# A change to a kernel

A Trainium2 kernel in raw Bass. Each change is traced through the code before it is run; then its result is given, and at the end why.

## The inputs

From the reference program:

~~~python
kernel_name = 'mk_recurrent_d1_jaxref_r8_6d21a3'
_drawn_inputs = setup_inputs
def setup_inputs(seed: int=0):
    np.random.seed(seed)
    _w = jnp.asarray
    def _L0_attn_setup():
        import math
        import jax, jax.numpy as jnp
        import numpy as np
        D_MODEL = 128
        N_HEADS = 16
        D_K = D_MODEL // N_HEADS
        THETA = 10000.0
        def _rope(t, cos, sin):
            B, H, S, d = t.shape
            tp = t.reshape(B, H, S, d // 2, 2)
            even, odd = (tp[..., 0], tp[..., 1])
            r_even = even * cos - odd * sin
            r_odd = even * sin + odd * cos
            return jnp.stack([r_even, r_odd], axis=-1).reshape(B, H, S, d)
        key = jax.random.key(seed)
        k1, k2, k3 = jax.random.split(key, 3)
        B, S = (2, 256)
        x = jax.random.normal(k1, (B, S, D_MODEL), dtype=jnp.float32)
        std_qkv = math.sqrt(2.0 / (D_MODEL + 3 * D_MODEL))
        std_out = math.sqrt(2.0 / (D_MODEL + D_MODEL))
        w_qkv = jnp.clip(jax.random.normal(k2, (3 * D_MODEL, D_MODEL), dtype=jnp.float32) * std_qkv, -3 * std_qkv, 3 * std_qkv)
        b_qkv = jnp.zeros((3 * D_MODEL,), dtype=jnp.float32)
        w_out = jnp.clip(jax.random.normal(k3, (D_MODEL, D_MODEL), dtype=jnp.float32) * std_out, -3 * std_out, 3 * std_out)
        b_out = jnp.zeros((D_MODEL,), dtype=jnp.float32)
        return {'x': x, 'w_qkv': w_qkv, 'b_qkv': b_qkv, 'w_out': w_out, 'b_out': b_out}
    _L0_attn_in = _L0_attn_setup()
    def _L0_ffn_setup():
        import jax, jax.numpy as jnp
        import numpy as np
        EPS = 1e-05
        def _quantize(W):
            gamma = jnp.mean(jnp.abs(W))
            return jnp.clip(jnp.round(W / (gamma + EPS)), -1.0, 1.0)
        key = jax.random.key(seed)
        k_x, k_w1, k_b1, k_w2, k_b2 = jax.random.split(key, 5)
        n_embd = 128
        d_ff = 4 * n_embd
        B, S = (4, 512)
        bound1 = 1.0 / np.sqrt(n_embd)
        bound2 = 1.0 / np.sqrt(d_ff)
        x = jax.random.normal(k_x, (B, S, n_embd), dtype=jnp.float32)
        W1 = jax.random.uniform(k_w1, (d_ff, n_embd), jnp.float32, -bound1, bound1)
        b1 = jax.random.uniform(k_b1, (d_ff,), jnp.float32, -bound1, bound1)
        W2 = jax.random.uniform(k_w2, (n_embd, d_ff), jnp.float32, -bound2, bound2)
        b2 = jax.random.uniform(k_b2, (n_embd,), jnp.float32, -bound2, bound2)
        return {'x': x, 'W1': W1, 'b1': b1, 'W2': W2, 'b2': b2}
    _L0_ffn_in = _L0_ffn_setup()
    _d = {'L0_attn_x': _L0_attn_in['x'], 'L0_attn_w_qkv': _L0_attn_in['w_qkv'], 'L0_attn_b_qkv': _L0_attn_in['b_qkv'], 'L0_attn_w_out': _L0_attn_in['w_out'], 'L0_attn_b_out': _L0_attn_in['b_out'], 'L0_ffn_W1': _L0_ffn_in['W1'], 'L0_ffn_b1': _L0_ffn_in['b1'], 'L0_ffn_W2': _L0_ffn_in['W2'], 'L0_ffn_b2': _L0_ffn_in['b2']}
    _x0 = _d['L0_attn_x']
    _d['L0_attn_x'] = jax.random.normal(jax.random.fold_in(jax.random.key(seed), 1), (16, 256, 128), dtype=_x0.dtype)
    del _x0
    return _d
def setup_inputs(seed=0):
    import zlib
    import numpy as np
    out = dict(_drawn_inputs(seed))
    spreads = {'L0_attn_b_qkv': (0.0, 0.1), 'L0_attn_b_out': (0.0, 0.1)}
    factors = {'L0_ffn_b1': 8.0, 'L0_ffn_b2': 200.0}
    for name, (base, spread) in spreads.items():
        noise = np.random.default_rng([zlib.crc32(name.encode()), seed]).standard_normal(out[name].shape)
        drawn = base * np.exp(spread * noise) if base else spread * noise
        out[name] = jnp.asarray(drawn.astype(out[name].dtype))
    for name, factor in factors.items():
        out[name] = (out[name] * factor).astype(out[name].dtype)
    return out
~~~

## The kernel

This version passes the check below. Parts that the changes do not touch are left out, as marked.

~~~python
from contextlib import ExitStack
import concourse.bass as bass
from concourse import mybir
F32 = mybir.dt.float32
BF16 = mybir.dt.bfloat16
F16 = mybir.dt.float16
ALU = mybir.AluOpType
ACT = mybir.ActivationFunctionType
AX_X = mybir.AxisListType.X
P = 128
DK = 8
QUAD = 32
LN_EPS = 1e-5
Q_EPS = 1e-5
SUM_EPS = 1e-8
MASKED = -1e30
PARTS = 3
ROWS = DK * PARTS * PARTS
SHIFT_ROWS = ROWS + PARTS
AHEAD = 4
STEPS = 12
PASS1 = 16
PASS2 = 33
def attention_ffn_gate(nc, x, w_qkv_t, b_qkv_all, w_out_t, b_out_col, w1_t, w1_rows, b1_cols,
                       w2_t, w2_rows, b2_col, ident_in, mask_in, rope_in, out):
    B, S, D = x.shape
    T = S // P
    H = D // DK
    F = w1_t.shape[1]
    FB = F // P
    G = H // 4
    SCALE = float(DK) ** -0.5
    NT = B * T
    HEADW = DK + 1
    assert T == 2 and D == P and G == 4 and FB == 4 and 3 * G == STEPS
    UNITS = [(g, kb, qb) for g in range(G) for kb, qb in ((0, 0), (0, 1), (1, 1))]
    NU = len(UNITS)
    with ExitStack() as ctx:
        def sb(name, shape, dt=F32):
            return ctx.enter_context(nc.sbuf_tensor(name, shape, dt))
        def sem(name):
            return ctx.enter_context(nc.semaphore(name))
# ... lines 43 to 50 left out
        wout = sb("wout", [P, D])
        bout = sb("bout", [P, 1])
# ... lines 53 to 63 left out
        w2q = sb("w2q", [P, FB, D])
# ... lines 65 to 70 left out
        xnT = sb("xnT", [P, 2, S])
# ... lines 72 to 86 left out
        mT = sb("mT", [PARTS * H, S], BF16)
        probs = sb("probs", [P, NU, 4, P])
        oT = sb("oT", [P, G, S])
        lsum = sb("lsum", [P, T, H])
        linv = sb("linv", [P, T, H])
        onorm = sb("onorm", [P, T, D])
        onT = sb("onT", [P, S])
        hT = sb("hT", [P, FB, S])
        zh = sb("zh", [P, S])
        th = sb("th", [P, S])
        gT = sb("gT", [P, AHEAD, S])
        sg = sb("sg", [P, S])
        res = sb("res", [P, 2, T, D])
        s1 = ctx.enter_context(nc.psum_tensor("s1", [P, 2, 512], F32))
        s2 = ctx.enter_context(nc.psum_tensor("s2", [P, 2, 512], F32))
        pv = ctx.enter_context(nc.psum_tensor("pv", [P, 2, 512], F32))
        misc = ctx.enter_context(nc.psum_tensor("misc", [P, 2, 512], F32))
# ... lines 104 to 108 left out
        shifts_loaded = sem("shifts_loaded")
# ... lines 110 to 122 left out
        xnT_ready = sem("xnT_ready")
        xnT_hi_ready = sem("xnT_hi_ready")
        xnT_lo_ready = sem("xnT_lo_ready")
        qkv_ps = sem("qkv_ps")
        qk_ready = sem("qk_ready")
        v_ready = sem("v_ready")
# ... lines 129 to 135 left out
        part_lo = sem("part_lo")
        partsT_ps = sem("partsT_ps")
        partsT_ready = sem("partsT_ready")
# ... lines 139 to 141 left out
        mT_ps = sem("mT_ps")
        mT_ready = sem("mT_ready")
# ... lines 144 to 149 left out
        o_ps = sem("o_ps")
        sum_ready = sem("sum_ready")
        onorm_ready = sem("onorm_ready")
        onT_ps = sem("onT_ps")
        onT_ready = sem("onT_ready")
        h_ps = sem("h_ps")
        h_ready = sem("h_ready")
        z_ps = sem("z_ps")
        zh_ready = sem("zh_ready")
        tanh_ready = sem("tanh_ready")
        g_ready = sem("g_ready")
        s_ps = sem("s_ps")
        sg_ready = sem("sg_ready")
        sgT_ps = sem("sgT_ps")
        res_ready = sem("res_ready")
        JOBS = [
            (0, "xnT", [(xnT_ready, 1, 1), (xnT_hi_ready, 1, 1)]),
            (1, "qkv0", [(qk_ready, 2, 1), (v_ready, 2, 1)]),
            (49, "o0", [(onorm_ready, 1, 1)]),
            (49, "o1", [(onorm_ready, 1, 1)]),
            (51, "onT", [(onT_ready, 1, 1)]),
            (3, "qkv1", [(qk_ready, 2, 2), (v_ready, 2, 2)]),
            (52, "proj", [(sg_ready, 1, 1)]),
            (40, "h1", [(h_ready, FB, 4)]),
            (29, "shift", [(mT_ready, 1, 1)]),
            (54, "back", [(res_ready, 1, 1)]),
            (42, "z", [(zh_ready, 1, 1)]),
            (33, "h0", [(h_ready, FB, 2)]),
            (10, "partsq", [(partsT_ready, 2, 1)]),
            (10, "partsk", [(partsT_ready, 2, 2)]),
        ]
        assert all(a[0] % STEPS <= b[0] % STEPS for a, b in zip(JOBS, JOBS[1:]))
        BANK = {name: n % 2 for n, (_, name, _) in enumerate(JOBS)}
        assert (BANK["o0"], BANK["o1"]) == (0, 1)
        NJ = len(JOBS)
        def at_step(table, step, t, known):
            for row in table:
                lag = row[0] // STEPS
                if row[0] % STEPS == step and 0 <= known - lag < B:
                    yield t - lag, known - lag, row
        def iterations(eng, body):
            for t in range(AHEAD):
                body(t, t)
            with eng.Fori(AHEAD, B - AHEAD + 1, AHEAD) as t0:
                for j in range(AHEAD):
                    body(t0 + j, AHEAD + j)
            for t in range(B, B + AHEAD):
                body(t, t)
        FIRST_PASS = [(PASS1 + u, u) for u in range(NU)]
        SECOND_PASS = [(PASS2 + u, u) for u in range(NU)]
        scratch = nc.dram_tensor("scratch", [2, 2, PARTS, D, S], BF16, kind="Internal").ap()
        block = ctx.enter_context(nc.Block())
        @block.sync
        def _(sp):
            half = NT // 2
            xt = x.rearrange("b (i p) d -> p (b i) d", p=P)
            sp.dma_start(xs[:, 0:half, :], xt[:, 0:half, :]).then_inc(x_loaded[0], 16)
            for dst, src in ((ident, ident_in), (mask, mask_in), (rope, rope_in)):
                sp.dma_start(dst[:], src).then_inc(consts_loaded, 16)
            for dst, src in ((wqkv, w_qkv_t), (bqkv, b_qkv_all), (wout, w_out_t), (bout, b_out_col),
                             (w1, w1_t), (w1n, w1_rows), (w2, w2_t), (w2n, w2_rows), (b1, b1_cols),
# ... lines 211 to 213 left out
            sp.wait_ge(stack_ones, 1)
            def spread(b, kb, side):
                sp.wait_ge(partsT_ready, 2 * b + side + 1)
                sp.dma_start(scratch[kb % 2, side].rearrange("c p s -> p c s"), partsT[:, side, :, :]
                             ).then_inc(spread_out[side], 16)
            def stack(b, kb, side):
                sp.wait_ge(spread_out[side], 16 * (b + 1))
                if side == 0:
                    src = scratch[kb % 2, 0].rearrange("c (d h) s -> (c d) (h s)", d=DK)
# ... lines 223 to 226 left out
                for n in range(PARTS):
                    rows = slice(DK * PARTS * n, DK * PARTS * (n + 1))
                    sp.dma_start(kstack[rows, kb % AHEAD, :, :].rearrange("p h s -> p (h s)"),
                                 scratch[kb % 2, 1].rearrange("c (d h) s -> d c (h s)", d=DK)
                                 ).then_inc(stacks_loaded[kb % 2], 16)
            def shift(b, kb):
                sp.wait_ge(mT_ready, b + 1)
                for c in range(PARTS):
                    sp.dma_start(qstack[ROWS + c:ROWS + c + 1, kb % AHEAD, :, :],
                                 mT[H * c:H * (c + 1), :]).then_inc(shifts_loaded, 16)
            def store(b, kb):
                sp.wait_ge(res_ready, b + 1)
                sp.dma_start(out[bass.ds(b, 1), :, :].rearrange("o (i p) d -> p (o i) d", p=P),
                             res[:, kb % 2, :, :]).then_inc(stored[kb % 2], 16)
            WORK = [(29, shift), (55, store), (10, spread, 0), (11, spread, 1), (11, stack, 0), (11, stack, 1)]
            def iteration(t, known):
                for step in range(STEPS):
                    for b, kb, (_, what, *args) in at_step(WORK, step, t, known):
                        what(b, kb, *args)
            iterations(sp, iteration)
            for s in stored:
                sp.wait_ge(s, 16 * B // 2)
        @block.tensor
        def _(pe):
            pe.wait_ge(abs_ready, 3)
            nc.tensor.matmul(misc[:, 0, 0:2], ones[:, :], wabs[:, :], start=True, stop=True).then_inc(gamma_sum, 1)
            pe.wait_ge(weights_ready, 2)
            pe.wait_ge(consts_ready, 2)
            pe.wait_ge(pv_zeroed, 1)
            pe.wait_ge(weights_loaded, 160)
            def job_bank(n, t, known):
                for back in range(2, 4 * NJ, 2):
                    m, it = (n - back) % NJ, (n - back) // NJ
                    lag = JOBS[m][0] // STEPS
                    if 0 <= known + it - lag < B:
                        for s, per, at in JOBS[m][2]:
                            pe.wait_ge(s, per * (t + it - lag) + at)
                        return
            def job(n, t, known, name, b, kb):
                bank = misc[:, BANK[name], :]
                job_bank(n, t, known)
                buf = kb % AHEAD
                if name == "xnT":
                    pe.wait_ge(xn_ready, 2 * b + 2)
                    for i in range(T):
                        mm = nc.tensor.transpose(bank[:, P * i:P * (i + 1)], xn[:, i, :], ident[:, :])
                    mm.then_inc(xnT_ps, 1)
                elif name in ("qkv0", "qkv1"):
                    i = int(name[-1])
                    pe.wait_ge(xnT_ready, b + 1)
                    nc.tensor.matmul(bank[:, 0:3 * D], xnT[:, kb % 2, P * i:P * (i + 1)], wqkv[:, :],
                                     start=True, stop=True).then_inc(qkv_ps, 1)
                elif name in ("partsq", "partsk"):
                    side = name == "partsk"
                    pe.wait_ge(part_lo, b + 1)
                    dst = bank.bitcast(BF16).rearrange("p (c s) -> p c s", s=S)
                    for c in range(PARTS):
                        for i in range(T):
                            mm = nc.tensor.transpose(dst[:, c, P * i:P * (i + 1)], parts[:, c, i, int(side), :],
                                                     ident_bf[:, :])
                    mm.then_inc(partsT_ps, 1)
                elif name == "shift":
                    pe.wait_ge(shift_step, 4 * b + 4)
                    dst = bank.bitcast(BF16)
                    for i in range(T):
                        mm = nc.tensor.transpose(dst[:, P * i:P * (i + 1)],
                                                 mparts[:, i, :, :].rearrange("p c h -> p (c h)"), ident_bf[:, :])
                    mm.then_inc(mT_ps, 1)
                elif name in ("h0", "h1"):
                    pe.wait_ge(xnT_lo_ready, b + 1)
                    pe.wait_ge(xnT_hi_ready, b + 1)
                    for f in range(2):
                        w = w1q[:, P * (2 * int(name[-1]) + f):P * (2 * int(name[-1]) + f + 1)]
                        for k, part in enumerate((xnT_hi, xnT_lo)):
                            mm = nc.tensor.matmul(bank[:, S * f:S * (f + 1)], w, part[:, buf, :],
                                                  start=k == 0, stop=k == 1)
                    mm.then_inc(h_ps, 1)
                elif name == "z":
                    pe.wait_ge(h_ready, FB * b + FB)
                    for f in range(FB // 2):
                        nc.tensor.matmul(bank[:, 0:S], w2q[:, f, :], hT[:, f, :], start=f == 0, stop=False)
                elif name in ("o0", "o1"):
                    i = int(name[-1])
                    pe.wait_ge(oT_ready, G * b + G)
                    for g in range(G):
                        mm = nc.tensor.transpose(bank[:, P * g:P * (g + 1)], oT[:, g, P * i:P * (i + 1)], ident[:, :])
                    mm.then_inc(o_ps, 1)
                elif name == "onT":
                    pe.wait_ge(onorm_ready, b + 1)
                    for i in range(T):
                        mm = nc.tensor.transpose(bank[:, P * i:P * (i + 1)], onorm[:, i, :], ident[:, :])
                    mm.then_inc(onT_ps, 1)
                elif name == "proj":
                    pe.wait_ge(onT_ready, b + 1)
                    nc.tensor.matmul(bank[:, 0:S], wout[:, :], onT[:, :], start=True, stop=True).then_inc(s_ps, 1)
                elif name == "back":
                    pe.wait_ge(sg_ready, b + 1)
                    for i in range(T):
                        mm = nc.tensor.transpose(bank[:, P * i:P * (i + 1)], sg[:, P * i:P * (i + 1)], ident[:, :])
                    mm.then_inc(sgT_ps, 1)
            def z_rest(b, kb):
                for f in range(FB // 2, FB):
                    mm = nc.tensor.matmul(misc[:, BANK["z"], 0:S], w2q[:, f, :], hT[:, f, :], start=False, stop=f == FB - 1)
                mm.then_inc(z_ps, 1)
            def pass1(b, kb, u):
                g, key, query = UNITS[u]
                if u == 0:
                    pe.wait_ge(stacks_loaded[kb % 2], 16 * (1 + PARTS) // 2 * (b - kb % 2) + 16 * (1 + PARTS))
                if kb > 0 or u >= 2:
                    pe.wait_ge(max_ready, NU * b + u - 1)
                bank = s1[:, u % 2, :]
                diagonal = key == query
                if diagonal:
                    nc.tensor.matmul(bank.rearrange("p (h k) -> p h k", h=4), ident_bf[:, :],
                                     mask_bf[:, :].unsqueeze(1).broadcast_to([P, 4, P]), start=True, stop=False)
                for j in range(4):
                    h = 4 * g + j
                    mm = nc.tensor.matmul(bank[:, P * j:P * (j + 1)],
                                          qstack[0:ROWS, kb % AHEAD, h, P * query:P * (query + 1)],
                                          kstack[0:ROWS, kb % AHEAD, h, P * key:P * (key + 1)],
                                          start=not diagonal, stop=not diagonal or j == 3)
                mm.then_inc(s1_ps, 1)
            def pass2(b, kb, u):
                g, key, query = UNITS[u]
                if u == 0:
                    pe.wait_ge(shifts_loaded, 16 * PARTS * (b + 1))
                if kb > 0 or u >= 2:
                    pe.wait_ge(exp_ready, NU * b + u - 1)
                for j in range(4):
                    h = 4 * g + j
                    mm = nc.tensor.matmul(s2[:, u % 2, P * j:P * (j + 1)],
                                          kstack[0:SHIFT_ROWS, kb % AHEAD, h, P * key:P * (key + 1)],
                                          qstack[0:SHIFT_ROWS, kb % AHEAD, h, P * query:P * (query + 1)],
                                          start=True, stop=True)
                mm.then_inc(s2_ps, 1)
            def weigh(b, kb, g):
                pe.wait_ge(causal_ready, 2 * G * b + 2 * g + 2)
                pe.wait_ge(exp_ready, NU * b + 3 * g + 3)
                pe.wait_ge(v_ready, 2 * b + 2)
                if kb > 0 or g >= 2:
                    pe.wait_ge(oT_ready, G * b + g - 1)
                for j in range(4):
                    nc.tensor.matmul(pv[QUAD * j:QUAD * j + HEADW, g % 2, 0:S], vaug[:, kb % AHEAD, 0, 4 * g + j, :],
                                     probs[:, 3 * g:3 * g + 2, j, :], start=True, stop=False)
                for j in range(4):
                    mm = nc.tensor.matmul(pv[QUAD * j:QUAD * j + HEADW, g % 2, P:S], vaug[:, kb % AHEAD, 1, 4 * g + j, :],
                                          probs[:, 3 * g + 2, j, :], start=False, stop=True)
                mm.then_inc(pv_ps, 1)
            WEIGH = [(PASS2 + 3 * g + 5, weigh, g) for g in range(G)] + [(43, z_rest)]
            def iteration(t, known):
                for step in range(STEPS):
                    for b, kb, (_, u) in at_step(FIRST_PASS, step, t, known):
                        pass1(b, kb, u)
                    for b, kb, (_, u) in at_step(SECOND_PASS, step, t, known):
                        pass2(b, kb, u)
                    for b, kb, row in at_step(JOBS, step, t, known):
                        job(JOBS.index(row), t, known, row[1], b, kb)
                    for b, kb, (_, what, *args) in at_step(WEIGH, step, t, known):
                        what(b, kb, *args)
            iterations(pe, iteration)
        @block.vector
        def _(dve):
            dve.memset(ones[:, :], 1.0).then_inc(abs_ready, 1)
            dve.memset(kstack[64:96, :, :, :], 1.0).then_inc(stack_ones, 1)
            dve.memset(vaug[:, :, :, :, DK:HEADW], 1.0).then_inc(v_ones, 1)
            dve.memset(pv[:, :, :], 0.0).then_inc(pv_zeroed, 1)
            dve.memset(mparts[:, :, :, :], 0.0).then_inc(mmax_ready, 1)
            dve.wait_ge(consts_loaded, 48)
            dve.tensor_copy(ident_bf[:, :], ident[:, :]).then_inc(consts_ready, 1)
            dve.tensor_copy(mask_bf[:, :], mask[:, :]).then_inc(consts_ready, 1)
            dve.wait_ge(weights_loaded, 160)
            nc.vector.tensor_reduce(wabs[:, 0:1], w1n[:, :, :], axis=mybir.AxisListType.XY, op=ALU.add,
                                    apply_absolute_value=True).then_inc(abs_ready, 1)
            nc.vector.tensor_reduce(wabs[:, 1:2], w2n[:, :], axis=AX_X, op=ALU.add,
                                    apply_absolute_value=True).then_inc(abs_ready, 1)
            dve.wait_ge(gamma_sum, 1)
            dve.tensor_scalar(gam[:, :], misc[:, 0, 0:2], 1.0 / (F * D), Q_EPS, ALU.mult, ALU.add).then_inc(quant_step, 1)
            dve.wait_ge(quant_step, 1)
            dve.tensor_scalar(thr[:, 0, :], gam[:, :], 0.5, None, ALU.mult).then_inc(quant_step, 1)
            dve.tensor_scalar(thr[:, 1, :], gam[:, :], -0.5, None, ALU.mult).then_inc(quant_step, 1)
            dve.wait_ge(quant_step, 3)
            w2flat = w2[:, :, :].rearrange("p f d -> p (f d)")
            w2qflat = w2q[:, :, :].rearrange("p f d -> p (f d)")
            for n, (w, q) in enumerate(((w1[:, :], w1q[:, :]), (w2flat, w2qflat))):
                dve.tensor_scalar(lowq[:, n, :], w, thr[:, 1, n:n + 1], None, ALU.is_lt).then_inc(quant_step, 1)
                dve.wait_ge(quant_step, 4 + n)
                nc.vector.scalar_tensor_tensor(q, w, thr[:, 0, n:n + 1], lowq[:, n, :], ALU.is_gt,
# ... lines 414 to 427 left out
            def maxima(b, kb, u):
                g, key, query = UNITS[u]
                dve.wait_ge(s1_ps, NU * b + u + 1)
                if u == 0 and kb > 1:
                    dve.wait_ge(shift_step, 4 * (b - 1))
                slot = {(0, 0): 0, (1, 1): 1, (0, 1): 2}[(key, query)]
                nc.vector.tensor_reduce(mx[:, kb % 2, slot, 4 * g:4 * g + 4], s1[:, u % 2, :].rearrange("p (h k) -> p h k", h=4),
                                        axis=AX_X, op=ALU.max).then_inc(max_ready, 1)
            def normalise(b, kb):
                if kb > 0:
                    dve.wait_ge(xnT_ps, b)
                for i in range(T):
                    tile = T * b + i
                    ti = bass.ds(tile, 1)
                    dve.tensor_scalar(xn[:, i:i + 1, :], xs[:, ti, :], mv_of(tile), rstd_of(tile),
                                      ALU.subtract, ALU.mult).then_inc(xn_ready, 1)
            def mv_of(tile):
                return mv[:, bass.ds(tile, 1), 0]
            def rstd_of(tile):
                return rstd[:, bass.ds(tile, 1)]
            def qkv(b, kb, i):
                dve.wait_ge(qkv_ps, 2 * b + i + 1)
                if kb > 0:
                    dve.wait_ge(part_lo, b)
                bank = misc[:, BANK[f"qkv{i}"], :]
                dve.tensor_tensor(qk[:, i, :], bank[:, 0:2 * D], bqkv[:, 0:2 * D], ALU.add).then_inc(qk_ready, 1)
                if kb >= AHEAD:
                    dve.wait_ge(pv_ps, G * (b - AHEAD + 1))
                dve.tensor_tensor(vaug[:, kb % AHEAD, i, :, 0:DK],
                                  bank[:, 2 * D:3 * D].rearrange("p (h d) -> p h d", d=DK),
                                  bqkv[:, 2 * D:3 * D].rearrange("p (h d) -> p h d", d=DK), ALU.add).then_inc(v_ready, 1)
            def partsT_copy(b, kb, side):
                dve.wait_ge(partsT_ps, 2 * b + side + 1)
                if kb > 0:
                    dve.wait_ge(spread_out[side], 16 * b)
                name = ("partsq", "partsk")[side]
                dve.tensor_copy(partsT[:, side, :, :],
                                misc[:, BANK[name], :].bitcast(BF16)[:, 0:PARTS * S].rearrange("p (c s) -> p c s", c=PARTS)
                                ).then_inc(partsT_ready, 1)
            def shift(b, kb):
                dve.wait_ge(max_ready, NU * b + NU)
                if kb > 0:
                    dve.wait_ge(mT_ps, b)
                dve.tensor_tensor(mx[:, kb % 2, 1, :], mx[:, kb % 2, 1, :], mx[:, kb % 2, 2, :], ALU.max).then_inc(mmax_ready, 1)
                dve.wait_ge(mmax_ready, b + 2)
                m = mx[:, kb % 2, 0:2, :]
                dve.tensor_scalar(mparts[:, :, 0, :], m, -1.0, None, ALU.mult).then_inc(shift_step, 1)
                dve.wait_ge(shift_step, 4 * b + 1)
                nc.vector.scalar_tensor_tensor(mrem[:, :, :], m, -1.0, mparts[:, :, 0, :], ALU.mult,
                                               ALU.subtract).then_inc(shift_step, 1)
                dve.wait_ge(shift_step, 4 * b + 2)
                dve.tensor_copy(mparts[:, :, 1, :], mrem[:, :, :]).then_inc(shift_step, 1)
                dve.wait_ge(shift_step, 4 * b + 3)
                dve.tensor_tensor(mparts[:, :, 2, :], mrem[:, :, :], mparts[:, :, 1, :], ALU.subtract).then_inc(shift_step, 1)
            def mT_copy(b, kb):
                dve.wait_ge(mT_ps, b + 1)
                if kb > 0:
                    dve.wait_ge(shifts_loaded, 16 * PARTS * b)
                dve.tensor_copy(mT[:, :], misc[0:PARTS * H, BANK["shift"], :].bitcast(BF16)[:, 0:S]).then_inc(mT_ready, 1)
            def onorm_make(b, kb):
                dve.wait_ge(o_ps, 2 * b + 2)
                heads = misc[:, :, :].rearrange("p i (h w) -> p i h w", w=QUAD)
                if kb > 0:
                    dve.wait_ge(onT_ps, b)
                dve.tensor_scalar(lsum[:, :, :], heads[:, :, :, DK], SUM_EPS, None, ALU.add).then_inc(sum_ready, 1)
                dve.wait_ge(sum_ready, 2 * b + 1)
                nc.vector.reciprocal(linv[:, :, :], lsum[:, :, :]).then_inc(sum_ready, 1)
                dve.wait_ge(sum_ready, 2 * b + 2)
                dve.tensor_tensor(onorm[:, :, :].rearrange("p i (h d) -> p (i h) d", d=DK),
                                  heads[:, :, :, 0:DK].rearrange("p i h d -> p (i h) d"),
                                  linv[:, :, :].rearrange("p i h -> p (i h)").unsqueeze(2).broadcast_to([P, T * H, DK]),
                                  ALU.mult).then_inc(onorm_ready, 1)
            def half_z(b, kb):
                dve.wait_ge(z_ps, b + 1)
                dve.tensor_scalar(zh[:, :], misc[:, BANK["z"], 0:S], b2[:, :], 0.5, ALU.add, ALU.mult).then_inc(zh_ready, 1)
            def silu(b, kb):
                dve.wait_ge(zh_ready, b + 1)
                dve.wait_ge(tanh_ready, b + 1)
                nc.vector.scalar_tensor_tensor(gT[:, kb % AHEAD, :], th[:, :], 1.0, zh[:, :],
                                               ALU.add, ALU.mult).then_inc(g_ready, 1)
            def gate(b, kb):
                dve.wait_ge(s_ps, b + 1)
                if kb > 0:
                    dve.wait_ge(sgT_ps, b)
                nc.vector.scalar_tensor_tensor(sg[:, :], misc[:, BANK["proj"], 0:S], bout[:, :], gT[:, kb % AHEAD, :],
                                               ALU.add, ALU.mult).then_inc(sg_ready, 1)
            def residual(b, kb):
                dve.wait_ge(sgT_ps, b + 1)
                if kb >= 2:
                    dve.wait_ge(stored[kb % 2], 8 * (b - kb % 2))
                dve.tensor_tensor(res[:, kb % 2, :, :], xs[:, bass.ds(T * b, T), :],
                                  misc[:, BANK["back"], 0:S].rearrange("p (i d) -> p i d", i=T), ALU.add).then_inc(res_ready, 1)
            WORK = [
                (0, normalise), (1, qkv, 0), (50, onorm_make), (3, qkv, 1), (53, gate), (28, shift), (29, mT_copy),
                (54, residual), (43, half_z), (44, silu), (10, partsT_copy, 0), (11, partsT_copy, 1),
            ]
            def iteration(t, known):
                for step in range(STEPS):
                    for b, kb, (_, u) in at_step(FIRST_PASS, step, t, known):
                        maxima(b, kb, u)
                    for b, kb, (_, what, *args) in at_step(WORK, step, t, known):
                        what(b, kb, *args)
            iterations(dve, iteration)
        @block.scalar
        def _(act):
            act.wait_ge(stat_step, 2 * NT + 1)
            nc.scalar.activation(std[:, :], mv[:, :, 1], ACT.Sqrt).then_inc(std_ready, 1)
            act.wait_ge(weights_ready, 2)
            def exponentials(b, kb, u):
                g = u // 3
                act.wait_ge(s2_ps, NU * b + u + 1)
                if kb > 0:
                    act.wait_ge(pv_ps, G * (b - 1) + g + 1)
                nc.scalar.activation(probs[:, u, :, :].rearrange("p h q -> p (h q)"), s2[:, u % 2, :], ACT.Exp,
                                     scale=SCALE).then_inc(exp_ready, 1)
            def xnT_copies(b, kb):
                src = misc[:, BANK["xnT"], 0:S]
                act.wait_ge(xnT_ps, b + 1)
                if kb >= 2:
                    act.wait_ge(qkv_ps, 2 * (b - 1))
                    act.wait_ge(xnT_lo_ready, b - 1)
                nc.scalar.copy(xnT[:, kb % 2, :], src).then_inc(xnT_ready, 1)
                if kb >= AHEAD:
                    act.wait_ge(h_ps, 2 * (b - AHEAD + 1))
                nc.scalar.copy(xnT_hi[:, kb % AHEAD, :], src).then_inc(xnT_hi_ready, 1)
            def high(b, kb):
                act.wait_ge(rotated, 2 * b + 2)
                if kb > 0:
                    act.wait_ge(partsT_ps, 2 * b)
                nc.scalar.copy(parts_flat(0), rot_flat).then_inc(part_hi, 1)
            def middle(b, kb):
                act.wait_ge(part_rem, b + 1)
                nc.scalar.copy(parts_flat(1), rem_flat).then_inc(part_mid, 1)
            rot_flat = rot[:, :, :].rearrange("p i n -> p (i n)")
            rem_flat = rem[:, :, :].rearrange("p i n -> p (i n)")
            def parts_flat(c):
                return parts[:, c, :, :, :].rearrange("p i s n -> p (i s n)")
            def hidden(b, kb, half):
                act.wait_ge(h_ps, 2 * b + half + 1)
                if kb > 0 and half == 0:
                    act.wait_ge(z_ps, b)
                for f in range(2):
                    n = 2 * half + f
                    nc.scalar.activation(hT[:, n, :], misc[:, BANK[f"h{half}"], S * f:S * (f + 1)], ACT.Relu,
                                         bias=b1[:, n:n + 1]).then_inc(h_ready, 1)
            def tanh_z(b, kb):
                act.wait_ge(zh_ready, b + 1)
                if kb > 0:
                    act.wait_ge(g_ready, b)
                nc.scalar.activation(th[:, :], zh[:, :], ACT.Tanh).then_inc(tanh_ready, 1)
            def oT_copy(b, kb, g):
                act.wait_ge(pv_ps, G * b + g + 1)
                if kb > 0 and g == 0:
                    act.wait_ge(o_ps, 2 * b)
                nc.scalar.copy(oT[:, g, :], pv[:, g % 2, 0:S]).then_inc(oT_ready, 1)
            def onT_copy(b, kb):
                act.wait_ge(onT_ps, b + 1)
                if kb > 0:
                    act.wait_ge(s_ps, b)
                nc.scalar.copy(onT[:, :], misc[:, BANK["onT"], 0:S]).then_inc(onT_ready, 1)
            WORK = [
                (0, xnT_copies), (51, onT_copy), (33, hidden, 0), (40, hidden, 1), (6, high), (8, middle),
                (43, tanh_z), *((PASS2 + 3 * g + 6, oT_copy, g) for g in range(G)),
            ]
            def iteration(t, known):
                for step in range(STEPS):
                    for b, kb, (_, u) in at_step(SECOND_PASS, step, t, known):
                        exponentials(b, kb, u)
                    for b, kb, (_, what, *args) in at_step(WORK, step, t, known):
                        what(b, kb, *args)
            iterations(act, iteration)
        @block.gpsimd
        def _(pool):
            pool.wait_ge(consts_loaded, 48)
            def low_x(b, kb):
                pool.wait_ge(xnT_ready, b + 1)
                pool.wait_ge(xnT_hi_ready, b + 1)
                if kb >= AHEAD:
                    pool.wait_ge(h_ps, 2 * (b - AHEAD + 1))
                pool.tensor_tensor(xnT_lo[:, kb % AHEAD, :], xnT[:, kb % 2, :], xnT_hi[:, kb % AHEAD, :],
                                   ALU.subtract).then_inc(xnT_lo_ready, 1)
            def rotate(b, kb, i):
                pool.wait_ge(qk_ready, 2 * b + i + 1)
                pair = lambda t, o: t[:, i, :].rearrange("p (n e h) -> p n e h", e=2, h=H)[:, :, o, :]
                table = lambda a, n: rope[:, i, a:a + n].unsqueeze(2).broadcast_to([P, n, H])
# ... lines 613 to 626 left out
            def parts_flat(c):
                return parts[:, c, :, :, :].rearrange("p i s n -> p (i s n)")
            def remainder(b, kb):
                pool.wait_ge(part_hi, b + 1)
                pool.wait_ge(rotated, 2 * b + 2)
                if kb > 0:
                    pool.wait_ge(part_lo, b)
                    pool.wait_ge(part_mid, b)
                pool.tensor_tensor(rem_flat, rot_flat, parts_flat(0), ALU.subtract).then_inc(part_rem, 1)
            def low(b, kb):
                pool.wait_ge(part_mid, b + 1)
                pool.wait_ge(part_rem, b + 1)
                pool.tensor_tensor(parts_flat(2), rem_flat, parts_flat(1), ALU.subtract).then_inc(part_lo, 1)
            def causal(b, kb, u):
                if UNITS[u][1] != UNITS[u][2]:
                    return
                pool.wait_ge(exp_ready, NU * b + u + 1)
                pool.sem_inc(exp_seen, 1)
                nc.gpsimd.affine_select(out=probs[:, u, :, :], in_=probs[:, u, :, :], pattern=[[0, 4], [1, P]],
                                        compare_op=ALU.is_ge, fill=0.0, base=0, channel_multiplier=-1
                                        ).then_inc(causal_ready, 1)
            WORK = [(1, low_x), (2, rotate, 0), (4, rotate, 1), (7, remainder), (8, low)]
            def iteration(t, known):
                for step in range(STEPS):
                    for b, kb, (_, u) in at_step(SECOND_PASS, step, t, known):
                        causal(b, kb, u)
                    for b, kb, (_, what, *args) in at_step(WORK, step, t, known):
                        what(b, kb, *args)
            iterations(pool, iteration)
def kernel(L0_attn_x, L0_attn_w_qkv, L0_attn_b_qkv, L0_attn_w_out, L0_attn_b_out, L0_ffn_W1, L0_ffn_b1,
# ... lines 657 to 661 left out
    B, S, D = x.shape
    F = L0_ffn_W1.shape[0]
# ... lines 664 to 669 left out
    rope = np.concatenate([np.tile(np.repeat(cos, 2, axis=1), (1, 2)), np.tile(-sin, (1, 2)), np.tile(sin, (1, 2))], axis=1)
# ... lines 671 to 688 left out
    args = [nc.dram_tensor(n, a.shape, mybir.dt.from_np(a.dtype), kind="ExternalInput").ap() for n, a in arrays.items()]
    args.append(nc.dram_tensor("y", x.shape, F32, kind="ExternalOutput").ap())
# ... lines 691 to 693 left out
~~~

## The check

Each version is built for the chip and then run in the instruction-level simulator with its race detector on. The run must end, and the outputs must be finite and agree with the reference within bounds. A version can fail by a data race, a semaphore race, a deadlock, NaN or inf, wrong values, a read of memory that it has not written, or a refusal by the build. The simulator fills memory that was never written with NaN and refuses most reads of bytes that still belong to an earlier tile.

## Change 1, to the kernel above

~~~diff
--- before.py
+++ after.py
@@ -19,8 +19,8 @@
 SHIFT_ROWS = ROWS + PARTS
 AHEAD = 4
 STEPS = 12
-PASS1 = 16
-PASS2 = 33
+PASS1 = 18
+PASS2 = 35
 def attention_ffn_gate(nc, x, w_qkv_t, b_qkv_all, w_out_t, b_out_col, w1_t, w1_rows, b1_cols,
                        w2_t, w2_rows, b2_col, ident_in, mask_in, rope_in, out):
     B, S, D = x.shape
@@ -163,25 +163,23 @@
         sgT_ps = sem("sgT_ps")
         res_ready = sem("res_ready")
         JOBS = [
-            (0, "xnT", [(xnT_ready, 1, 1), (xnT_hi_ready, 1, 1)]),
-            (1, "qkv0", [(qk_ready, 2, 1), (v_ready, 2, 1)]),
-            (49, "o0", [(onorm_ready, 1, 1)]),
-            (49, "o1", [(onorm_ready, 1, 1)]),
-            (51, "onT", [(onT_ready, 1, 1)]),
-            (3, "qkv1", [(qk_ready, 2, 2), (v_ready, 2, 2)]),
-            (52, "proj", [(sg_ready, 1, 1)]),
-            (40, "h1", [(h_ready, FB, 4)]),
-            (29, "shift", [(mT_ready, 1, 1)]),
-            (54, "back", [(res_ready, 1, 1)]),
-            (42, "z", [(zh_ready, 1, 1)]),
-            (33, "h0", [(h_ready, FB, 2)]),
-            (10, "partsq", [(partsT_ready, 2, 1)]),
-            (10, "partsk", [(partsT_ready, 2, 2)]),
+            (2, "xnT", [(xnT_ready, 1, 1), (xnT_hi_ready, 1, 1)]),
+            (51, "o1", [(onorm_ready, 2, 1)]),
+            (52, "o0", [(onorm_ready, 2, 2)]),
+            (5, "qkv0", [(qk_ready, 2, 1), (v_ready, 2, 1)]),
+            (6, "qkv1", [(qk_ready, 2, 2), (v_ready, 2, 2)]),
+            (55, "onT", [(onT_ready, 1, 1)]),
+            (31, "shift", [(mT_ready, 1, 1)]),
+            (32, "h1", [(h_ready, FB, 4)]),
+            (57, "proj", [(sg_ready, 1, 1)]),
+            (33, "z", [(zh_ready, 1, 1)]),
+            (22, "h0", [(h_ready, FB, 2)]),
+            (59, "back", [(res_ready, 1, 1)]),
+            (12, "partsq", [(partsT_ready, 2, 1)]),
+            (13, "partsk", [(partsT_ready, 2, 2)]),
         ]
-        assert all(a[0] % STEPS <= b[0] % STEPS for a, b in zip(JOBS, JOBS[1:]))
-        BANK = {name: n % 2 for n, (_, name, _) in enumerate(JOBS)}
+        BANK = {name: own % 2 for own, name, _ in JOBS}
         assert (BANK["o0"], BANK["o1"]) == (0, 1)
-        NJ = len(JOBS)
         def at_step(table, step, t, known):
             for row in table:
                 lag = row[0] // STEPS
@@ -238,7 +236,7 @@
                 sp.wait_ge(res_ready, b + 1)
                 sp.dma_start(out[bass.ds(b, 1), :, :].rearrange("o (i p) d -> p (o i) d", p=P),
                              res[:, kb % 2, :, :]).then_inc(stored[kb % 2], 16)
-            WORK = [(29, shift), (55, store), (10, spread, 0), (11, spread, 1), (11, stack, 0), (11, stack, 1)]
+            WORK = [(31, shift), (59, store), (12, spread, 0), (13, spread, 1), (13, stack, 0), (13, stack, 1)]
             def iteration(t, known):
                 for step in range(STEPS):
                     for b, kb, (_, what, *args) in at_step(WORK, step, t, known):
@@ -254,17 +252,17 @@
             pe.wait_ge(consts_ready, 2)
             pe.wait_ge(pv_zeroed, 1)
             pe.wait_ge(weights_loaded, 160)
-            def job_bank(n, t, known):
-                for back in range(2, 4 * NJ, 2):
-                    m, it = (n - back) % NJ, (n - back) // NJ
-                    lag = JOBS[m][0] // STEPS
-                    if 0 <= known + it - lag < B:
-                        for s, per, at in JOBS[m][2]:
-                            pe.wait_ge(s, per * (t + it - lag) + at)
+            def job_bank(step, t, known):
+                for back in range(2, 4 * STEPS, 2):
+                    then, it = (step - back) % STEPS, (step - back) // STEPS
+                    jobs = list(at_step(JOBS, then, t + it, known + it))
+                    for b, _, (_, _, readers) in jobs:
+                        for s, per, at in readers:
+                            pe.wait_ge(s, per * b + at)
+                    if jobs:
                         return
-            def job(n, t, known, name, b, kb):
+            def job(name, b, kb):
                 bank = misc[:, BANK[name], :]
-                job_bank(n, t, known)
                 buf = kb % AHEAD
                 if name == "xnT":
                     pe.wait_ge(xn_ready, 2 * b + 2)
@@ -289,7 +287,7 @@
                     pe.wait_ge(shift_step, 4 * b + 4)
                     dst = bank.bitcast(BF16)
                     for i in range(T):
-                        mm = nc.tensor.transpose(dst[:, P * i:P * (i + 1)],
+                        mm = nc.tensor.transpose(dst[:, 2 * S + P * i:2 * S + P * (i + 1)],
                                                  mparts[:, i, :, :].rearrange("p c h -> p (c h)"), ident_bf[:, :])
                     mm.then_inc(mT_ps, 1)
                 elif name in ("h0", "h1"):
@@ -303,8 +301,9 @@
                     mm.then_inc(h_ps, 1)
                 elif name == "z":
                     pe.wait_ge(h_ready, FB * b + FB)
-                    for f in range(FB // 2):
-                        nc.tensor.matmul(bank[:, 0:S], w2q[:, f, :], hT[:, f, :], start=f == 0, stop=False)
+                    for f in range(FB):
+                        mm = nc.tensor.matmul(bank[:, 0:S], w2q[:, f, :], hT[:, f, :], start=f == 0, stop=f == FB - 1)
+                    mm.then_inc(z_ps, 1)
                 elif name in ("o0", "o1"):
                     i = int(name[-1])
                     pe.wait_ge(oT_ready, G * b + G)
@@ -312,22 +311,18 @@
                         mm = nc.tensor.transpose(bank[:, P * g:P * (g + 1)], oT[:, g, P * i:P * (i + 1)], ident[:, :])
                     mm.then_inc(o_ps, 1)
                 elif name == "onT":
-                    pe.wait_ge(onorm_ready, b + 1)
+                    pe.wait_ge(onorm_ready, 2 * b + 2)
                     for i in range(T):
                         mm = nc.tensor.transpose(bank[:, P * i:P * (i + 1)], onorm[:, i, :], ident[:, :])
                     mm.then_inc(onT_ps, 1)
                 elif name == "proj":
                     pe.wait_ge(onT_ready, b + 1)
-                    nc.tensor.matmul(bank[:, 0:S], wout[:, :], onT[:, :], start=True, stop=True).then_inc(s_ps, 1)
+                    nc.tensor.matmul(bank[:, S:2 * S], wout[:, :], onT[:, :], start=True, stop=True).then_inc(s_ps, 1)
                 elif name == "back":
                     pe.wait_ge(sg_ready, b + 1)
                     for i in range(T):
                         mm = nc.tensor.transpose(bank[:, P * i:P * (i + 1)], sg[:, P * i:P * (i + 1)], ident[:, :])
                     mm.then_inc(sgT_ps, 1)
-            def z_rest(b, kb):
-                for f in range(FB // 2, FB):
-                    mm = nc.tensor.matmul(misc[:, BANK["z"], 0:S], w2q[:, f, :], hT[:, f, :], start=False, stop=f == FB - 1)
-                mm.then_inc(z_ps, 1)
             def pass1(b, kb, u):
                 g, key, query = UNITS[u]
                 if u == 0:
@@ -372,15 +367,18 @@
                     mm = nc.tensor.matmul(pv[QUAD * j:QUAD * j + HEADW, g % 2, P:S], vaug[:, kb % AHEAD, 1, 4 * g + j, :],
                                           probs[:, 3 * g + 2, j, :], start=False, stop=True)
                 mm.then_inc(pv_ps, 1)
-            WEIGH = [(PASS2 + 3 * g + 5, weigh, g) for g in range(G)] + [(43, z_rest)]
+            WEIGH = [(PASS2 + 3 * g + 5, weigh, g) for g in range(G)]
             def iteration(t, known):
                 for step in range(STEPS):
                     for b, kb, (_, u) in at_step(FIRST_PASS, step, t, known):
                         pass1(b, kb, u)
                     for b, kb, (_, u) in at_step(SECOND_PASS, step, t, known):
                         pass2(b, kb, u)
-                    for b, kb, row in at_step(JOBS, step, t, known):
-                        job(JOBS.index(row), t, known, row[1], b, kb)
+                    jobs = list(at_step(JOBS, step, t, known))
+                    if jobs:
+                        job_bank(step, t, known)
+                    for b, kb, (_, name, _) in jobs:
+                        job(name, b, kb)
                     for b, kb, (_, what, *args) in at_step(WEIGH, step, t, known):
                         what(b, kb, *args)
             iterations(pe, iteration)
@@ -479,24 +477,18 @@
                 dve.tensor_copy(mparts[:, :, 1, :], mrem[:, :, :]).then_inc(shift_step, 1)
                 dve.wait_ge(shift_step, 4 * b + 3)
                 dve.tensor_tensor(mparts[:, :, 2, :], mrem[:, :, :], mparts[:, :, 1, :], ALU.subtract).then_inc(shift_step, 1)
-            def mT_copy(b, kb):
-                dve.wait_ge(mT_ps, b + 1)
-                if kb > 0:
-                    dve.wait_ge(shifts_loaded, 16 * PARTS * b)
-                dve.tensor_copy(mT[:, :], misc[0:PARTS * H, BANK["shift"], :].bitcast(BF16)[:, 0:S]).then_inc(mT_ready, 1)
-            def onorm_make(b, kb):
-                dve.wait_ge(o_ps, 2 * b + 2)
-                heads = misc[:, :, :].rearrange("p i (h w) -> p i h w", w=QUAD)
+            def onorm_make(b, kb, n):
+                i = T - 1 - n
+                dve.wait_ge(o_ps, 2 * b + n + 1)
+                heads = misc[:, BANK[f"o{i}"], :].rearrange("p (h w) -> p h w", w=QUAD)
                 if kb > 0:
                     dve.wait_ge(onT_ps, b)
-                dve.tensor_scalar(lsum[:, :, :], heads[:, :, :, DK], SUM_EPS, None, ALU.add).then_inc(sum_ready, 1)
-                dve.wait_ge(sum_ready, 2 * b + 1)
-                nc.vector.reciprocal(linv[:, :, :], lsum[:, :, :]).then_inc(sum_ready, 1)
-                dve.wait_ge(sum_ready, 2 * b + 2)
-                dve.tensor_tensor(onorm[:, :, :].rearrange("p i (h d) -> p (i h) d", d=DK),
-                                  heads[:, :, :, 0:DK].rearrange("p i h d -> p (i h) d"),
-                                  linv[:, :, :].rearrange("p i h -> p (i h)").unsqueeze(2).broadcast_to([P, T * H, DK]),
-                                  ALU.mult).then_inc(onorm_ready, 1)
+                dve.tensor_scalar(lsum[:, i, :], heads[:, :, DK], SUM_EPS, None, ALU.add).then_inc(sum_ready, 1)
+                dve.wait_ge(sum_ready, 4 * b + 2 * n + 1)
+                nc.vector.reciprocal(linv[:, i, :], lsum[:, i, :]).then_inc(sum_ready, 1)
+                dve.wait_ge(sum_ready, 4 * b + 2 * n + 2)
+                dve.tensor_tensor(onorm[:, i, :].rearrange("p (h d) -> p h d", d=DK), heads[:, :, 0:DK],
+                                  linv[:, i, :].unsqueeze(2).broadcast_to([P, H, DK]), ALU.mult).then_inc(onorm_ready, 1)
             def half_z(b, kb):
                 dve.wait_ge(z_ps, b + 1)
                 dve.tensor_scalar(zh[:, :], misc[:, BANK["z"], 0:S], b2[:, :], 0.5, ALU.add, ALU.mult).then_inc(zh_ready, 1)
@@ -509,7 +501,7 @@
                 dve.wait_ge(s_ps, b + 1)
                 if kb > 0:
                     dve.wait_ge(sgT_ps, b)
-                nc.vector.scalar_tensor_tensor(sg[:, :], misc[:, BANK["proj"], 0:S], bout[:, :], gT[:, kb % AHEAD, :],
+                nc.vector.scalar_tensor_tensor(sg[:, :], misc[:, BANK["proj"], S:2 * S], bout[:, :], gT[:, kb % AHEAD, :],
                                                ALU.add, ALU.mult).then_inc(sg_ready, 1)
             def residual(b, kb):
                 dve.wait_ge(sgT_ps, b + 1)
@@ -518,8 +510,8 @@
                 dve.tensor_tensor(res[:, kb % 2, :, :], xs[:, bass.ds(T * b, T), :],
                                   misc[:, BANK["back"], 0:S].rearrange("p (i d) -> p i d", i=T), ALU.add).then_inc(res_ready, 1)
             WORK = [
-                (0, normalise), (1, qkv, 0), (50, onorm_make), (3, qkv, 1), (53, gate), (28, shift), (29, mT_copy),
-                (54, residual), (43, half_z), (44, silu), (10, partsT_copy, 0), (11, partsT_copy, 1),
+                (51, onorm_make, 0), (52, onorm_make, 1), (5, qkv, 0), (6, qkv, 1), (30, shift), (33, half_z), (57, gate),
+                (35, silu), (59, residual), (0, normalise), (12, partsT_copy, 0), (13, partsT_copy, 1),
             ]
             def iteration(t, known):
                 for step in range(STEPS):
@@ -580,14 +572,19 @@
                 if kb > 0 and g == 0:
                     act.wait_ge(o_ps, 2 * b)
                 nc.scalar.copy(oT[:, g, :], pv[:, g % 2, 0:S]).then_inc(oT_ready, 1)
+            def mT_copy(b, kb):
+                act.wait_ge(mT_ps, b + 1)
+                if kb > 0:
+                    act.wait_ge(shifts_loaded, 16 * PARTS * b)
+                nc.scalar.copy(mT[:, :], misc[0:PARTS * H, BANK["shift"], :].bitcast(BF16)[:, 2 * S:3 * S]).then_inc(mT_ready, 1)
             def onT_copy(b, kb):
                 act.wait_ge(onT_ps, b + 1)
                 if kb > 0:
                     act.wait_ge(s_ps, b)
                 nc.scalar.copy(onT[:, :], misc[:, BANK["onT"], 0:S]).then_inc(onT_ready, 1)
             WORK = [
-                (0, xnT_copies), (51, onT_copy), (33, hidden, 0), (40, hidden, 1), (6, high), (8, middle),
-                (43, tanh_z), *((PASS2 + 3 * g + 6, oT_copy, g) for g in range(G)),
+                (2, xnT_copies), (31, mT_copy), (55, onT_copy), (32, hidden, 1), (9, high), (22, hidden, 0), (10, middle),
+                (34, tanh_z), *((PASS2 + 3 * g + 6, oT_copy, g) for g in range(G)),
             ]
             def iteration(t, known):
                 for step in range(STEPS):
@@ -645,7 +642,7 @@
                 nc.gpsimd.affine_select(out=probs[:, u, :, :], in_=probs[:, u, :, :], pattern=[[0, 4], [1, P]],
                                         compare_op=ALU.is_ge, fill=0.0, base=0, channel_multiplier=-1
                                         ).then_inc(causal_ready, 1)
-            WORK = [(1, low_x), (2, rotate, 0), (4, rotate, 1), (7, remainder), (8, low)]
+            WORK = [(3, low_x), (5, rotate, 0), (6, rotate, 1), (9, remainder), (11, low)]
             def iteration(t, known):
                 for step in range(STEPS):
                     for b, kb, (_, u) in at_step(SECOND_PASS, step, t, known):
~~~

### Trace

1. The hunks, in order.
- PASS1 goes from 16 to 18 and PASS2 from 33 to 35, which moves pass1, maxima, pass2, exponentials, weigh, oT_copy and causal.
- JOBS is renumbered and reordered, BANK becomes `own % 2`, and `onorm_ready` counts 2 per batch. The sorted-order assert and NJ go.
- SP's WORK moves shift, store, spread and stack.
- `job_bank(step, t, known)` now searches back by steps, not by job numbers.
- The shift transpose goes to bf16 columns 512:768 of its bank, and mT_copy reads there.
- z is one four-matmul group, and z_rest goes.
- onT waits `2 * b + 2`. proj writes columns S:2S, where gate reads.
- PE calls job_bank once per step.
- onorm_make is split in two, o1 first.
- mT_copy moves from VectorE to ScalarE.
- The other WORK tables are renumbered.

2. Bank map, as step, lag, bank: partsq 0,1,0; partsk 1,1,1; xnT 2,0,0; o1 3,4,1; o0 4,4,0; qkv0 5,0,1; qkv1 6,0,0; onT 7,4,1; shift 7,2,1; h1 8,2,0; proj 9,4,1; z 9,2,1; h0 10,1,0; back 11,4,1. Bank equals step parity. STEPS is even, so parity survives the wrap, and the o0/o1 assert holds. Two steps hold two jobs in one bank: 7 and 9.

3. Step 7: can PE write shift into bank 1 while ScalarE copies onT out of it? The Trainium skill's PSUM page makes a TensorE write against a ScalarE read in the same bank and quadrant a collision, even at disjoint columns. PE issues onT, then shift. ScalarE's table has `(31, mT_copy)` before `(55, onT_copy)`, and mT_copy waits `mT_ps >= b + 1`, which the last shift transpose raises. Both reads follow both writes. The ranges are fp32 0:256 and 256:384, disjoint. In the last iterations shift is absent and onT is alone.

4. Step 9: proj is issued before z. VectorE has `(33, half_z)` ahead of `(57, gate)`, and half_z waits z_ps, raised after proj and all four z matmuls. z's start=True clears has_written bits over the bank, but proj is a finished single matmul and its data stays. The same shape of order closes this pair.

5. onorm_make: with n=0, i=1 and it waits o_ps 2b+1, raised by o1 at step 3. With n=1, i=0 and it waits 2b+2. sum_ready runs 4b+1, 4b+2, 4b+3, 4b+4. onorm_ready reaches 2b+2 before onT. JOBS gives o1 `(onorm_ready, 2, 1)` and o0 `(onorm_ready, 2, 2)`. The counts agree.

6. z and h: h0(b) runs at iteration b+1 step 10, h1(b) at b+2 step 8, h0(b+1) at b+2 step 10, so h_ps still counts 2b+1, 2b+2. hidden half 0 of batch b+1 waits z_ps ≥ b+1; z(b) is at b+2 step 9, ahead of that h0. zh is overwritten by half_z(b+1) only after silu(b) on VectorE, which waited tanh_ready. No cycle appears.

7. Other moves. vaug: qkv0 at iteration b step 5 waits pv_ps 4(b-3); weigh(b-4, 3) is at iteration b step 1. oT: oT_copy g=0 of b+1 is at b+4 step 5, after o0(b) at b+4 step 4. high at step 9 follows rotate at steps 5 and 6; low at step 11 precedes partsq one iteration later. The last lag is 4, covered by B + AHEAD. The inner bodies of rotate and stack are partly left out; the printed waits show no deadlock.

8. Now job_bank by hand. Is every previous user of a bank found in the loop body? Within one iteration (it=0) the loop body has known 4..7 and lags up to 4, so every job exists. Only steps 0 and 1 look back across an iteration.
Step 0: back=2 gives then=10, it=-1, job h0, lag 1. For known=4, 4-1-1=2: found.
Step 1: back=2 gives then=11, it=-1, job back, lag 4. For known=4, 4-1-4=-1, and `0 <= known - lag < B` rejects it. The search continues: then=9, it=-1 yields only z (4-1-2=1), and job_bank returns with a wait on zh_ready alone.

9. Is that harmless? `eng.Fori(AHEAD, B - AHEAD + 1, AHEAD)` with B=16 runs t0 = 4, 8, 12, each time with `body(t0 + j, AHEAD + j)`. The j=0 body is emitted once, with known=4. At t=4 no batch -1 exists, so the omission is right. At t=8 iteration 7 did run back for b=3, and at t=12 iteration 11 ran back for b=7. No wait for `res_ready` is emitted on either trip.

10. Accesses at t=8. PE at iteration 7 step 11 transposes sg into bank 1 columns 0:256 and raises sgT_ps to 4. VectorE's residual(b=3) then reads `misc[:, BANK["back"], 0:S]`. PE goes on to iteration 8 step 1, where partsk for b=7 writes bf16 0:768, fp32 columns 0:384, of bank 1. The bytes overlap.

11. Does another wait order residual before partsk?
- pass1 at step 0 (u=6) waits max_ready 12b+5, and at step 1 (u=7) 12b+6. The latter needs maxima u=5, which VectorE issues at iteration 7 step 11 ahead of WORK, so ahead of residual. maxima u=6 comes after residual, but is first awaited by u=8 at step 2.
- pass2 u=1 and u=2 wait exp_ready from ScalarE; exponentials wait s2_ps and pv_ps, neither following residual.
- partsq waits h0's h_ready (ScalarE) and part_lo 8. low on GpSimd depends on part_mid and part_rem, which go back to VectorE's qk_ready of iteration 7 steps 5 and 6 and to nothing behind residual.
- partsk waits part_lo 8 and zh_ready 6, both earlier than residual(3).
- SP's store follows res_ready, but PE's next wait on a DMA semaphore is stacks_loaded at step 6.
- xn_ready, from normalise after residual, is awaited by xnT at step 2, one step too late.
None closes it. The loops are per engine, and no barrier between them is printed.

12. Weighing: the double-use steps 7 and 9, the counts and the buffer lifetimes hold. The unguarded place is partsk on the second and third loop trips: TensorE overwrites bank 1 with nothing ordering it after VectorE's read of the back result. Iterations before t=8 show no earlier fault. The missing order holds on every schedule; overlap in time is only likely, so wrong values or a silent escape rank below a race report. The forecast is a data race on misc bank 1.

Verdict before the run: it fails with a data race (chance of passing: 7 in 100).

### Result

The version failed with a data race.

~~~text
PsumBankConflict: PSUM bank conflict (core 0): PE WRITE(misc) and the earlier DVE READ(misc) both use PSUM bank 7, partitions 0-31, and nothing orders them: the earlier instruction is DVE instruction #296 and engine PE is only synchronized with DVE instructions through #294.
Prior Instruction I-3570 : DVE TensorTensor out=[dt.float32@res_set+256:[[512, 128], [1, 256]]] in=[dt.float32@xs_set:R[DVE_tmp_3575][[4096, 128], [1, 256]], dt.float32@misc_set+512:[[1024, 128], [1, 256]]] op=AluOpType.add  update:S[res_ready]++1
Current Instruction I-752 :  PE Matmult wait:S[part_lo]>=R[PE_PE_iterations_fori_698_i_snap_701] out=[dt.bfloat16@misc_set+1024:[[2048, 128], [1, 128]]] in=[dt.bfloat16@ident_bf_set:[[128, 128], [1, 128]], dt.bfloat16@parts_set+128:[[1536, 128], [1, 128]]] start_tensor_calc=True stop_tensor_calc=True is_transpose=True tile_size=(128, 128) tile_position=(0, 0) 
~~~

## Trying a fix

Steps 8 to 11 already found this. The message's DVE TensorTensor at `misc_set+512`, raising `res_ready`, is `residual`; the PE transpose into `misc_set+1024`, from `parts_set+128`, is `partsk`. Since `known` is 4 there, `job_bank` omits `res_ready` on later trips. A repair can supply that wait.

~~~diff
--- before.py
+++ after.py
@@ -278,4 +278,6 @@
                     side = name == "partsk"
                     pe.wait_ge(part_lo, b + 1)
+                    if side and kb == AHEAD - 1:
+                        pe.wait_ge(res_ready, b - (AHEAD - 1))
                     dst = bank.bitcast(BF16).rearrange("p (c s) -> p c s", s=S)
                     for c in range(PARTS):
~~~

The added wait falls in the body with `known` 4, where partsk has b = t - 1. It asks for t - 4 results: 0 at t=4, 4 at t=8 and 8 at t=12, exactly the residuals through the preceding iteration. No residual counted depends on this partsk, so no cycle arises. Other bodies keep the wait from `job_bank`. The remaining risks are a zero count in a register and a later fault in lines left out; neither seems likely. Chance of passing: 84 in 100.

The patched version passed the check.

The run confirms that the missing `res_ready` wait was the fault and that a count of 0 at t=4 does no harm; it was not made on a chip. The patch cures the fault, and keeps the whole change. It gives up only the chance for partsk to overtake `residual`, which was the race. `job_bank` itself still rejects batch -1, so another lag-4 job placed at step 10 or 11 could lose its wait likewise.

## Why change 1 failed

The deciding rule is the PSUM page's: a TensorE write against a VectorE read in one bank and quadrant is a hardware error, so a semaphore has to order them. Before the change the lookups that crossed an iteration landed on `partsq` and `partsk`, then of lag 0, and in the loop body were always found. A run on a chip would raise that error whenever the two overlap in time.

The trace in hindsight. Steps 8 to 11 decided it: the rejected lookup, the later trips of the body, the overlap in the bank, and the search for another ordering wait. The first run bears them out, though its message names no trip. Recounted, `zh_ready` 6, `part_lo` 8 and `sgT_ps` 4 hold. Step 7 rested partly on left-out lines of rotate and stack; the patched version, which leaves those lines alone, ran without a deadlock.

To carry over. When waits are chosen by a build-time batch index inside a loop body that is emitted once and run several times, test the body's smallest index against the largest lag looked up across the iteration edge. A job absent on the first trip may be present on later ones.
